# A change to a kernel

A Trainium2 kernel in raw Bass. Each change is traced through the code before it is run; then its result is given, and at the end why.

## The inputs

From the reference program:

~~~python
kernel_name = 'mk_lm_tower_d1_tok_ids1024_r4_bd1f98'
~~~

The reference program's inputs, by name, type and shape:

~~~text
x: int32 [32, 128]
L0_tok_emb0: float32 [5000, 256]
L0_tok_emb1: float32 [5000, 64]
L0_tok_emb2: float32 [40000, 16]
L0_tok_emb3: float32 [217735, 4]
L0_tok_proj0: float32 [256, 256]
L0_tok_proj1: float32 [256, 64]
L0_tok_proj2: float32 [256, 16]
L0_tok_proj3: float32 [256, 4]
L0_attn_W_kqv: float32 [256, 768]
L0_attn_b_kqv: float32 [768]
L0_attn_W_proj: float32 [256, 256]
L0_attn_b_proj: float32 [256]
L0_attn_slopes: float32 [16]
L0_ffn_gate_weight: float32 [32, 256]
L0_ffn_gate_up_proj: float32 [32, 384, 256]
L0_ffn_down_proj: float32 [32, 256, 192]
~~~

## The kernel

This version passes the check below. Parts that the changes do not touch are left out, as marked.

~~~python
import concourse.bass as bass
from concourse import mybir
from contextlib import ExitStack
def kernel_body(
    nc: bass.Bass,
    tokens: bass.AP,
    emb0: bass.AP,
    emb1: bass.AP,
    emb2: bass.AP,
    emb3: bass.AP,
    proj0: bass.AP,
    proj1: bass.AP,
    proj2: bass.AP,
    proj3: bass.AP,
    w_kqv: bass.AP,
    b_kqv: bass.AP,
    w_proj: bass.AP,
    b_proj: bass.AP,
    slopes: bass.AP,
    gate_weight: bass.AP,
    gate_up_proj: bass.AP,
    down_proj: bass.AP,
    out: bass.AP,
):
    fp32, bf16, i32 = mybir.dt.float32, mybir.dt.bfloat16, mybir.dt.int32
    ALU = mybir.AluOpType
    ACT = mybir.ActivationFunctionType
    AX = mybir.AxisListType
    P = 128
    NB, S = tokens.shape
    DM = emb0.shape[1]
    KC = DM // P
    NTOK = NB * S
    EMBS = [emb0, emb1, emb2, emb3]
    PROJS = [proj0, proj1, proj2, proj3]
    WIDTHS = [e.shape[1] for e in EMBS]
    STARTS = [sum(WIDTHS[:n]) for n in range(4)]
    FIRST_ID = [sum(e.shape[0] for e in EMBS[:n]) for n in range(4)]
    EW = sum(WIDTHS)
    ER = EW - KC * P
    H = slopes.shape[0]
    D = DM // H
    NC = 4
    HC = H // NC
    PAIRS = P // (2 * D)
    NE, F2, _ = gate_up_proj.shape
    F = F2 // 2
    F1 = F - P
    CAP = 256
    CC = CAP // P
    XW = DM + NE
    NEG = 1e30
    BIG = float(1 << 24)
    EPS = 1e-5
    QSCALE = -float(D) ** -0.5
    def head_of(c, j):
        return (j // 2) * 2 * PAIRS + 2 * c + j % 2
    xrow = nc.dram_tensor("xrow", (NTOK + CAP, XW), fp32).ap()
    counts_dram = nc.dram_tensor("counts_dram", (NB, NE, S), bf16).ap()
    ctx = ExitStack()
    with ctx:
        def sb(name, shape, dt=fp32):
            return ctx.enter_context(nc.sbuf_tensor(name, shape, dt))
        def pb(name, shape, dt=fp32):
            return ctx.enter_context(nc.psum_tensor(name, shape, dt))
        def sem(name):
            return ctx.enter_context(nc.semaphore(name))
        ident = sb("ident", [P, P])
        upper_f = sb("upper_f", [P, P])
        upper = sb("upper", [P, P], bf16)
        ones = sb("ones", [P, P], bf16)
        rel_i = sb("rel_i", [P, S], i32)
        rel = sb("rel", [P, S])
        bias_neg = sb("bias_neg", [P, NC, HC, S])
        slopes_b = sb("slopes_b", [P, H])
        slopes_n = sb("slopes_n", [P, H])
        minus_half = sb("minus_half", [P, 1])
        part_i = sb("part_i", [P, 1], i32)
        part_b = sb("part_b", [P, 1], i32)
        even = sb("even", [P, 1])
        odd = sb("odd", [P, 1])
        ids_rows = sb("ids_rows", [NB, S], i32)
        ids_f = sb("ids_f", [NB, S])
# ... lines 84 to 89 left out
        projT_r = sb("projT_r", [ER, DM])
# ... lines 91 to 99 left out
        wkqv = sb("wkqv", [P, KC, 3 * DM])
        wq = sb("wq", [P, KC, DM])
        wproj = sb("wproj", [P, KC, DM])
        zeros = sb("zeros", [P, CC, XW])
# ... lines 104 to 142 left out
        cum_p = sb("cum_p", [NB, NE, S], bf16)
        slot_i = sb("slot_i", [NB, CAP], i32)
        slot_row = sb("slot_row", [NB, CAP])
        seq_i = sb("seq_i", [NB, 1], i32)
        seq_col = sb("seq_col", [NB, 2], bf16)
        slotp_i = sb("slotp_i", [P, CC], i32)
        slotp = sb("slotp", [P, CC])
        spare = sb("spare", [P, CC])
        before = sb("before", [NB, 2, CAP])
        onehot = sb("onehot", [NB, 2, CAP], bf16)
# ... lines 153 to 163 left out
        gu = sb("gu", [P, 2, F2 // P, DM])
        dn = sb("dn", [P, 2, KC, F])
        guT = sb("guT", [P, 2, KC, F2])
# ... lines 167 to 172 left out
        bank = [pb(f"bank{n}", [P, 512]) for n in range(8)]
# ... lines 174 to 179 left out
        yT_ps, ln1T_ps = bank[5][:, 0:DM], bank[5][:, 0:DM]
        proj_ps = bank[6][:, 0:DM]
        logit_ps = bank[6][:, 256:256 + NE]
        cnt_ps = bank[6][0:NE, 384:384 + S]
        y_ps = bank[7][:, 0:H * (D + 1)].rearrange("p (h d) -> p h d", h=H)
        gate_ps, mixed_ps, up_ps = bank[0][:, 0:CAP], bank[1][:, 0:CAP], bank[2][:, 0:CAP]
        eo_ps = bank[3]
        guT_ps = bank[4:6]
        dnT_ps = bank[6]
        xgT_ps = bank[7]
        weights_in = sem("weights_in")
        ids_in = sem("ids_in")
        small_in = sem("small_in")
        pool_const = sem("pool_const")
        pool_step = sem("pool_step")
        ids_float = sem("ids_float")
        setup_T = sem("setup_T")
        dve_step = sem("dve_step")
        ids_ready = sem("ids_ready")
        setup_ready = sem("setup_ready")
        zeros_ready = sem("zeros_ready")
        spare_out = sem("spare_out")
        emb_clear = sem("emb_clear")
        idx_copied = sem("idx_copied")
        gathered = [sem(f"gathered{n}") for n in range(2)]
        embT_done = sem("embT_done")
# ... lines 206 to 252 left out
        cnt_copied = sem("cnt_copied")
        h1_out = [sem(f"h1_out{n}") for n in range(2)]
        row_out = [sem(f"row_out{n}") for n in range(2)]
        cnt_out = [sem(f"cnt_out{n}") for n in range(2)]
        cum_in = sem("cum_in")
        cum_clear = sem("cum_clear")
        p1_left = sem("p1_left")
        before_ready = sem("before_ready")
        onehot_ready = sem("onehot_ready")
        rows_done = sem("rows_done")
        count_ready = sem("count_ready")
        row_a = sem("row_a")
        row_b = sem("row_b")
        row_c = sem("row_c")
        rows_ready = sem("rows_ready")
# ... lines 268 to 270 left out
        gu_in = [sem(f"gu_in{n}") for n in range(2)]
        dn_in = [sem(f"dn_in{n}") for n in range(2)]
        guT_done = sem("guT_done")
        dnT_done = sem("dnT_done")
        wT_copied_act = sem("wT_copied_act")
        wT_copied_dve = sem("wT_copied_dve")
# ... lines 277 to 281 left out
        hT_ready = sem("hT_ready")
        eo_done = sem("eo_done")
        eo_ready = sem("eo_ready")
        added = [sem(f"added{n}") for n in range(2)]
        block = ctx.enter_context(nc.Block())
        AHEAD, BEHIND = 3, 3
        FULL_LO, FULL_HI = BEHIND + 3, NB - AHEAD - 1
        def steps(eng, step):
            for i in range(-AHEAD, FULL_LO):
                step(i, i % 2, lambda lag, i=i: 0 <= i + lag < NB)
            with eng.Fori(FULL_LO // 2, FULL_HI // 2) as t:
                for par in range(2):
                    step(2 * t + par, par, lambda lag: True)
            for i in range(FULL_HI, NB + BEHIND):
                step(i, i % 2, lambda lag, i=i: 0 <= i + lag < NB)
        def known(v):
            return isinstance(v, int)
        def wait(eng, s, v):
            if not known(v) or v > 0:
                eng.wait_ge(s, v)
        @block.sync
        def _(sp):
            sp.dma_start(ids_rows[:], tokens).then_inc(ids_in, 16)
            for n in range(4):
                sp.dma_start(proj_rows[:, :, STARTS[n]:STARTS[n] + WIDTHS[n]],
                             PROJS[n].rearrange("(c p) d -> p c d", p=P)).then_inc(small_in, 16)
            sp.dma_start(gate_rows[:], gate_weight).then_inc(small_in, 16)
            sp.dma_start(bias_rows[:], b_kqv.rearrange("(c p) -> c p", p=P)).then_inc(small_in, 16)
            sp.dma_start(slopes_b[:], slopes.partition_broadcast(P)).then_inc(small_in, 16)
            sp.dma_start(wkqv[:], w_kqv.rearrange("(c p) n -> p c n", p=P)).then_inc(weights_in, 16)
            sp.dma_start(wproj[:], w_proj.rearrange("(c p) n -> p c n", p=P)).then_inc(weights_in, 16)
            sp.dma_start(vbias[:], b_kqv[2 * DM:3 * DM].partition_broadcast(P)).then_inc(weights_in, 16)
            sp.dma_start(pbias[:], b_proj.partition_broadcast(P)).then_inc(weights_in, 16)
            sp.wait_ge(zeros_ready, 1)
            sp.dma_start(xrow[NTOK:NTOK + CAP, :].rearrange("(c p) w -> p c w", p=P), zeros[:]).then_inc(spare_out, 16)
            sp.dma_start(out[NTOK:NTOK + CAP, :].rearrange("(c p) w -> p c w", p=P),
                         zeros[:, :, 0:DM]).then_inc(spare_out, 16)
            def step(i, par, has):
                if has(-3):
                    b, p = i - 3, 1 - par
                    wait(sp, row_ready, b + 1)
                    sp.dma_start(xrow[bass.ds(b * S, S), :], xr[:, p, :]).then_inc(row_out[p], 16)
                if has(-1):
                    b, p = i - 1, 1 - par
                    wait(sp, h1_ready, b + 1)
                    sp.dma_start(out[bass.ds(b * S, S), :], h1[:, p, :]).then_inc(h1_out[p], 16)
                if has(-3):
                    b, p = i - 3, 1 - par
                    wait(sp, cnt_copied, b + 1)
                    sp.dma_start(counts_dram[bass.ds(b, 1), :, :].rearrange("b e s -> e (b s)"),
                                 cnt[:, p, :]).then_inc(cnt_out[p], 16)
            steps(sp, step)
            for n in range(2):
                sp.wait_ge(cnt_out[n], 16 * NB // 2)
            sp.dma_start(cum[:], counts_dram).then_inc(cum_in, 16)
            sp.wait_ge(cum_clear, 1)
            sp.dma_start(cum_p[1:NB, :, :], counts_dram[0:NB - 1, :, :]).then_inc(cum_in, 16)
            def load(e, p, t):
                if not (known(e) and e < 2):
                    wait(sp, guT_done, e - 1)
                    wait(sp, dnT_done, e - 1)
                rows = gate_up_proj[bass.ds(e, 1), :, :].rearrange("e (a f) h -> f (e a) h", a=2)
                sp.dma_start(gu[:, p, 0:3:2, :], rows[0:P, :, :]).then_inc(gu_in[p], 16)
                for a in range(2):
                    sp.dma_start(gu[a * F1:(a + 1) * F1, p, 1, :], rows[P:F, a, :]).then_inc(gu_in[p], 16)
                sp.dma_start(dn[:, p, :, :], down_proj[bass.ds(e, 1), :, :].rearrange("e (c p) f -> p (e c) f", p=P)
                             ).then_inc(dn_in[p], 16)
            load(0, 0, 0)
            load(1, 1, 0)
            with sp.Fori(1, NE // 2) as t:
                for p in range(2):
                    load(2 * t + p, p, t)
            for n in range(2):
                sp.wait_ge(added[n], 16 * CC * NE // 2)
        @block.gpsimd
        def _(pool):
# ... lines 358 to 364 left out
            nc.gpsimd.iota(slotp_i[:], pattern=[[P, CC]], base=0, channel_multiplier=1)
            pool.wait_ge(pool_step, 2)
            nc.gpsimd.affine_select(out=ident[:], in_=ident[:], compare_op=ALU.not_equal, fill=1.0, base=0,
                                    pattern=[[-1, P]], channel_multiplier=1)
            nc.gpsimd.affine_select(out=upper_f[:], in_=upper_f[:], compare_op=ALU.is_ge, fill=0.0, base=0,
                                    pattern=[[1, P]], channel_multiplier=-1).then_inc(pool_const, 1)
            def prepare_gather(b, p, t):
                wait(pool, embT_done, b - 1)
                wait(pool, gathered[p], 64 * t)
                nc.gpsimd.tensor_copy(idx[:, p, :], ids_all[:, bass.ds(b, 1), :].rearrange("p b n -> p (b n)")
                                      ).then_inc(idx_copied, 1)
                nc.gpsimd.memset(emb[:, p, :], 0.0).then_inc(emb_clear, 1)
                wait(pool, emb_clear, b + 1)
                wait(pool, idx_copied, b + 1)
            def gather(p):
                for n in range(4):
                    nc.gpsimd.indirect_dma_start(
                        out=emb[:, p, STARTS[n]:STARTS[n] + WIDTHS[n]], out_offset=None, in_=EMBS[n],
                        in_offset=bass.IndirectOffsetOnAxis(ap=idx[:, p, n:n + 1], axis=0),
                        bounds_check=EMBS[n].shape[0] - 1, oob_is_err=False).then_inc(gathered[p], 16)
            def step(i, par, has, t):
                if has(3):
                    prepare_gather(i + 3, 1 - par, t(3))
                if has(0):
                    b, p = i, par
                    wait(pool, h_copied, b + 1)
                    wait(pool, h1_ready, b - 1)
                    nc.gpsimd.tensor_tensor(hb[:, p, :], h_all[:, bass.ds(b, 1), :].rearrange("p b n -> p (b n)"),
                                            pbias[:], ALU.add).then_inc(hb_ready, 1)
                if has(3):
                    gather(1 - par)
                if has(2):
                    b, p = i + 2, par
                    wait(pool, var1_ready, b + 1)
                    nc.gpsimd.tensor_tensor(rs1[:, p, :], ve1[:, p, :], minus_half[:], ALU.pow).then_inc(rs1_ready, 1)
                if has(-1):
                    b, p = i - 1, 1 - par
                    wait(pool, var2_ready, b + 1)
                    nc.gpsimd.tensor_tensor(rs2[:, p, :], ve2[:, p, :], minus_half[:], ALU.pow).then_inc(rs2_ready, 1)
            pool.wait_ge(ids_ready, 1)
            pool.wait_ge(weights_in, 64)
            for i in range(-AHEAD, FULL_LO):
                step(i, i % 2, lambda lag, i=i: 0 <= i + lag < NB, lambda lag, i=i: (i + lag) // 2)
            with pool.Fori(FULL_LO // 2, FULL_HI // 2) as t:
                for par in range(2):
                    step(2 * t + par, par, lambda lag: True, lambda lag: t + (par + lag) // 2)
            for i in range(FULL_HI, NB + BEHIND):
                step(i, i % 2, lambda lag, i=i: 0 <= i + lag < NB, lambda lag, i=i: (i + lag) // 2)
            pool.wait_ge(spare_out, 32)
            for n in range(2):
                pool.wait_ge(row_out[n], 16 * NB // 2)
                pool.wait_ge(h1_out[n], 16 * NB // 2)
            def fetch(e, p, t):
                wait(pool, rows_ready, e + 1)
                wait(pool, xg_in[p], 16 * CC * t)
                wait(pool, xgT_done, e - 1)
                wait(pool, wcol_ready, e - 1)
                nc.gpsimd.tensor_copy(gidx[:, p, :], rows_all[:, bass.ds(e, 1), :].rearrange("p e c -> p (e c)")
                                      ).then_inc(gidx_copied, 1)
                pool.wait_ge(spare_out, 32)
                wait(pool, gidx_copied, e + 1)
                for c in range(CC):
                    nc.gpsimd.indirect_dma_start(
# ... lines 428 to 457 left out
        def _(act):
            def exps(i, p, c):
                wait(act, min_ready, NC * i + c + 1)
                for j in range(HC):
                    last = nc.scalar.activation(sc[:, p, c, j, :], sc[:, p, c, j, :], ACT.Exp,
                                                bias=mn[:, p, c, j:j + 1], scale=-1.0)
                last.then_inc(prob_ready, 1)
            def probT_copy(i, c):
                wait(act, probT_done, NC * i + c + 1)
                wait(act, pv_done, NC * i + c - 1)
                nc.scalar.copy(pT[:, c % 2, :, :], probT_ps[c % 2][:].rearrange("p (j s) -> p j s", j=HC)
                               ).then_inc(probT_copied, 1)
            def step(i, par, has):
                if has(2):
                    b, p = i + 2, par
                    wait(act, embT_done, b + 1)
                    nc.scalar.copy(embT[:, p, 0:KC * P], embT_ps[:, 0:KC * P])
                    nc.scalar.copy(embT[0:ER, p, KC * P:], embT_ps[0:ER, KC * P:(KC + 1) * P]).then_inc(embT_copied, 1)
                if has(0):
                    exps(i, par, 0)
                if has(-3):
                    b, p = i - 3, 1 - par
                    wait(act, nmax_ready, b + 1)
                    nc.scalar.activation(ex[:, p, :], logits[:, p, :], ACT.Exp, bias=nmax[:, p, :]).then_inc(ex_ready, 1)
                if has(2):
                    b = i + 2
                    wait(act, h_done, b + 1)
                    nc.scalar.copy(h_all[:, bass.ds(b, 1), :].rearrange("p b n -> p (b n)"), h_ps).then_inc(h_copied, 1)
                if has(0):
                    exps(i, par, 1)
                if has(1):
                    b, p = i + 1, 1 - par
                    wait(act, ln1T_done, b + 1)
                    nc.scalar.copy(ln1T[:, p, :], ln1T_ps).then_inc(ln1T_copied, 1)
                if has(0):
                    probT_copy(i, 0)
                if has(-1):
                    b, p = i - 1, 1 - par
                    wait(act, yT_done, b + 1)
                    nc.scalar.copy(yT[:, p, :], yT_ps).then_inc(yT_copied, 1)
                if has(0):
                    exps(i, par, 2)
                    probT_copy(i, 1)
                    exps(i, par, 3)
                    probT_copy(i, 2)
                if has(-2):
                    b, p = i - 2, par
                    wait(act, ln2T_done, b + 1)
                    nc.scalar.copy(ln2T[:, p, :], ln2T_ps).then_inc(ln2T_copied, 1)
                if has(0):
                    probT_copy(i, 3)
            steps(act, step)
            def weights(e, p):
                wait(act, guT_done, e + 1)
                nc.scalar.copy(guT[:, p, 0, :], guT_ps[0][:, 0:F2])
                wait(act, dnT_done, e + 1)
                nc.scalar.copy(dnT[:, p, 0, :], dnT_ps[:, 0:DM])
                nc.scalar.copy(dnT[0:F1, p, 1, :], dnT_ps[0:F1, DM:2 * DM]).then_inc(wT_copied_act, 1)
                wait(act, xgT_done, e + 1)
                nc.scalar.copy(xgT[:, p, :, :], xgT_ps[:].rearrange("p (c s) -> p c s", c=KC)).then_inc(xgT_copied, 1)
            def silus(e):
                wait(act, gate_done, 3 * e + 2)
                wait(act, hT_ready, e)
                nc.scalar.activation(silu_a[:], gate_ps, ACT.Silu)
                nc.scalar.activation(silu_b[:], mixed_ps[0:F1, :], ACT.Silu).then_inc(silu_ready, 1)
            weights(0, 0)
            silus(0)
# ... lines 525 to 534 left out
        def _(dve):
            v = nc.vector
            chain = [0]
            def link(ins):
                chain[0] += 1
                ins.then_inc(dve_step, 1)
                dve.wait_ge(dve_step, chain[0])
            v.memset(zeros[:], 0.0).then_inc(zeros_ready, 1)
            v.memset(ones[:], 1.0)
            v.memset(seen[:, 1, :], 0.0)
            v.memset(vv[:, :, :, D:D + 1], 1.0)
            v.memset(cum_p[:], 0.0).then_inc(cum_clear, 1)
            dve.wait_ge(ids_in, 16)
            v.tensor_copy(ids_f[:], ids_rows[:]).then_inc(ids_float, 1)
            dve.wait_ge(pool_const, 1)
            v.tensor_copy(upper[:], upper_f[:])
            v.tensor_copy(rel[:], rel_i[:])
            v.tensor_copy(slot_row[:], slot_i[:])
            v.memset(seq_col[:, 1:2], 1.0)
            v.tensor_copy(seq_col[:, 0:1], seq_i[:])
            v.tensor_copy(slotp[:], slotp_i[:])
            v.tensor_scalar(spare[:], slotp_i[:], float(NTOK - P), None, ALU.add)
            link(v.tensor_scalar(part_b[:], part_i[:], D, None, ALU.bitwise_and))
            link(v.tensor_scalar(even[:], part_b[:], 0.0, None, ALU.is_equal))
            v.tensor_scalar(odd[:], even[:], -1.0, 1.0, ALU.mult, ALU.add)
            dve.wait_ge(setup_T, 1)
            link(v.tensor_copy(ids_t[:], bank[3][:, 0:NB]))
            for n in range(4):
                v.tensor_scalar(low[:, n, :], ids_t[:], float(FIRST_ID[n]), BIG, ALU.is_lt, ALU.mult)
                last = v.tensor_scalar(shifted[:, n, :], ids_t[:], -float(FIRST_ID[n]), None, ALU.add)
            link(last)
            v.tensor_tensor(ids_all[:].rearrange("p b n -> p n b"), low[:], shifted[:], ALU.add).then_inc(ids_ready, 1)
            dve.wait_ge(setup_T, 2)
            v.tensor_copy(projT[:], bank[0][:].rearrange("p (c n) -> p c n", c=KC))
            v.tensor_copy(projT_r[:], bank[1][0:ER, 0:DM])
            v.tensor_copy(gateT[:], bank[2][:, 0:KC * NE].rearrange("p (c n) -> p c n", c=KC))
            link(v.tensor_copy(bias_t[:], bank[2][:, 128:128 + 3 * KC]))
            v.tensor_scalar(qbias[:], bias_t[:, KC:2 * KC], QSCALE, None, ALU.mult)
            v.tensor_scalar(kbias_even[:], bias_t[:, 0:KC], even[:], None, ALU.mult)
            v.tensor_scalar(kbias_odd[:], bias_t[:, 0:KC], odd[:], None, ALU.mult)
            dve.wait_ge(weights_in, 64)
            v.tensor_scalar(wq[:], wkqv[:, :, DM:2 * DM], QSCALE, None, ALU.mult)
            link(v.tensor_scalar(slopes_n[:], slopes_b[:], -1.0, None, ALU.mult))
            for c in range(NC):
                for j in range(HC):
                    n = head_of(c, j)
                    last = v.tensor_scalar(bias_neg[:, c, j, :], rel[:], slopes_n[:, n:n + 1], None, ALU.mult)
            link(last)
            link(v.tensor_scalar(rel[:], rel[:], 0.0, NEG, ALU.is_gt, ALU.mult))
            for c in range(NC):
                for j in range(HC):
                    last = v.tensor_tensor(bias_neg[:, c, j, :], bias_neg[:, c, j, :], rel[:], ALU.add)
            last.then_inc(setup_ready, 1)
            dve.wait_ge(setup_ready, 1)
            def scores(i, p, c):
                n = NC * i + c
                wait(dve, score_done, n + 1)
                if c == 0:
                    wait(dve, pv_done, NC * (i - 1))
                v.tensor_tensor(sc[:, p, c, :, :], score_ps[c % 2][:].rearrange("p (j s) -> p j s", j=HC),
                                bias_neg[:, c, :, :], ALU.add).then_inc(score_read, 1)
                wait(dve, score_read, n + 1)
                v.tensor_reduce(mn[:, p, c, :], sc[:, p, c, :, :], axis=AX.X, op=ALU.min).then_inc(min_ready, 1)
            def variance(st, mv, ve, b, mv_done, var_ready):
                v.bn_aggr(mv, st).then_inc(mv_done, 1)
                wait(dve, mv_done, b + 1)
                v.tensor_scalar(ve, mv[:, 1:2], EPS, None, ALU.add).then_inc(var_ready, 1)
            def step(i, par, has, t):
                if has(0):
                    scores(i, par, 0)
                    wait(dve, v_done, i + 1)
                    wait(dve, pv_done, NC * (i - 1))
                    v.tensor_tensor(vv[:, par, :, 0:D], v_ps.rearrange("p (h d) -> p h d", h=H),
                                    vbias[:].rearrange("p (h d) -> p h d", h=H), ALU.add).then_inc(v_ready, 1)
                if has(-3):
                    b, p = i - 3, 1 - par
# ... lines 611 to 685 left out
                if has(-3):
                    b, p = i - 3, 1 - par
                    wait(dve, cnt_done, b + 1)
                    wait(dve, cnt_out[p], 16 * t(-3))
                    v.tensor_scalar(cnt[:, p, :], cnt_ps, float(CAP), None, ALU.min).then_inc(cnt_copied, 1)
                if has(-1):
                    b, p = i - 1, 1 - par
                    wait(dve, rs2_ready, b + 1)
                    wait(dve, row_out[p], 16 * t(-1))
                    v.tensor_scalar(xr[:, p, 0:DM], h1[:, p, :], mv2[:, p, 0:1], rs2[:, p, :],
                                    ALU.subtract, ALU.mult).then_inc(ln2_ready, 1)
            for i in range(-AHEAD, FULL_LO):
                step(i, i % 2, lambda lag, i=i: 0 <= i + lag < NB, lambda lag, i=i: (i + lag) // 2)
            with dve.Fori(FULL_LO // 2, FULL_HI // 2) as t:
                for par in range(2):
                    step(2 * t + par, par, lambda lag: True, lambda lag: t + (par + lag) // 2)
            for i in range(FULL_HI, NB + BEHIND):
                step(i, i % 2, lambda lag, i=i: 0 <= i + lag < NB, lambda lag, i=i: (i + lag) // 2)
            dve.wait_ge(cum_in, 32)
            def spread(e, p):
                wait(dve, onehot_ready, e - 1)
                v.tensor_scalar(before[:, p, :], slot_row[:], cum_p[:, bass.ds(e, 1), S - 1:S].rearrange("b e s -> b (e s)"),
                                None, ALU.is_lt).then_inc(before_ready, 1)
                wait(dve, before_ready, e + 1)
                wait(dve, rows_done, e - 1)
                v.scalar_tensor_tensor(onehot[:, p, :], slot_row[:],
                                       cum[:, bass.ds(e, 1), S - 1:S].rearrange("b e s -> b (e s)"),
                                       before[:, p, :], ALU.is_lt, ALU.subtract).then_inc(onehot_ready, 1)
            cumrow_ps = eo_ps[:, 0:CC * S].rearrange("p (c s) -> p c s", c=CC)
            base_ps = eo_ps[:, CC * S:CC * S + 2 * CC].rearrange("p (c k) -> p c k", c=CC)
            def number(e, p):
                wait(dve, rows_done, e + 1)
                for c in range(CC):
                    v.tensor_scalar(le[:, p, c, :], cumrow_ps[:, c, :], slotp[:, c:c + 1], None, ALU.is_le, ALU.add,
                                    accum_out=nle[:, p, c:c + 1])
                v.tensor_tensor(t_a[:, p, :], base_ps[:, :, 1], spare[:], ALU.mult).then_inc(row_a, 1)
                wait(dve, row_a, e + 1)
                v.tensor_tensor(t_b[:, p, :], spare[:], t_a[:, p, :], ALU.subtract).then_inc(row_b, 1)
                v.tensor_tensor(t_c[:, p, :], base_ps[:, :, 0], nle[:, p, :], ALU.add).then_inc(row_c, 1)
                wait(dve, row_b, e + 1)
                wait(dve, row_c, e + 1)
                v.tensor_tensor(rows_all[:, bass.ds(e, 1), :].rearrange("p e c -> p (e c)"), t_b[:, p, :], t_c[:, p, :],
                                ALU.add).then_inc(rows_ready, 1)
            def weights(e, p):
                wait(dve, guT_done, e + 1)
                v.tensor_copy(guT[:, p, 1, :], guT_ps[1][:, 0:F2]).then_inc(wT_copied_dve, 1)
            def take_weights(e, p, t):
                wait(dve, xg_in[p], 16 * CC * (t + 1))
                wait(dve, eo_ready, e - 1)
                v.tensor_copy(wcol[:, p, :], xg[:, p, :, bass.ds(e + DM, 1)].rearrange("p c o -> p (c o)")
                              ).then_inc(wcol_ready, 1)
            def gates(e):
                wait(dve, silu_ready, e + 1)
                wait(dve, gate_done, 3 * e + 3)
                wait(dve, eo_done, e)
                v.tensor_tensor(hT_a[:], silu_a[:], up_ps, ALU.mult)
                v.tensor_tensor(hT_b[:], silu_b[:], mixed_ps[F1:P, :], ALU.mult).then_inc(hT_ready, 1)
            def weigh(e, p, t):
                wait(dve, eo_done, e + 1)
                wait(dve, wcol_ready, e + 1)
                wait(dve, added[p], 16 * CC * t)
                for c in range(CC):
                    last = v.tensor_scalar(eo[:, p, c, :], eo_ps[:, c * DM:(c + 1) * DM], wcol[:, p, c:c + 1], None,
                                           ALU.mult)
                last.then_inc(eo_ready, 1)
            spread(0, 0)
            number(0, 0)
            spread(1, 1)
            number(1, 1)
            weights(0, 0)
            take_weights(0, 0, 0)
            def expert(e, p, t, ids, more):
                if ids:
                    spread(e + 2, p)
                gates(e)
                if ids:
                    number(e + 2, p)
                if more:
                    weights(e + 1, 1 - p)
                    take_weights(e + 1, 1 - p, t + p)
                weigh(e, p, t)
# ... lines 767 to 774 left out
        def _(pe):
            mm, tr = nc.tensor.matmul, nc.tensor.transpose
            pe.wait_ge(pool_const, 1)
            pe.wait_ge(ids_float, 1)
            tr(bank[3][:, 0:NB], ids_f[:], ident[0:NB, 0:NB]).then_inc(setup_T, 1)
            pe.wait_ge(small_in, 16 * 7)
            for c in range(KC):
                for r in range(KC):
                    tr(bank[0][:, c * DM + r * P:c * DM + (r + 1) * P], proj_rows[:, r, c * P:(c + 1) * P], ident[:])
            for r in range(KC):
                tr(bank[1][0:ER, r * P:(r + 1) * P], proj_rows[:, r, KC * P:EW], ident[:])
                tr(bank[2][:, r * NE:(r + 1) * NE], gate_rows[:, r * P:(r + 1) * P], ident[0:NE, 0:NE])
            tr(bank[2][:, 128:128 + 3 * KC], bias_rows[:], ident[0:3 * KC, 0:3 * KC]).then_inc(setup_T, 1)
            pe.wait_ge(setup_ready, 1)
            def transposed(dst, src, done):
                for c in range(KC):
                    last = tr(dst[:, c * P:(c + 1) * P], src[:, c * P:(c + 1) * P], ident[:])
                last.then_inc(done, 1)
            def score(i, p, c):
                n = NC * i + c
                if c == 0:
                    wait(pe, qk_ready, i + 1)
                wait(pe, score_read, n - 1)
                if c == 1:
                    wait(pe, v_ready, i + 1)
                rows = slice(2 * D * c, 2 * D * (c + 1))
                for r in range(KC):
                    last = mm(score_ps[c % 2][:, r * 2 * S:(r + 1) * 2 * S], qT[rows, p, r, :],
                              kT[rows, p, r, :, :].rearrange("p a s -> p (a s)"), start=True, stop=True)
                last.then_inc(score_done, 1)
            def probT(i, p, c):
                n = NC * i + c
                wait(pe, prob_ready, n + 1)
                wait(pe, probT_copied, n - 1)
                for j in range(HC):
                    last = tr(probT_ps[c % 2][:, j * S:(j + 1) * S], sc[:, p, c, j, :], ident[:])
                last.then_inc(probT_done, 1)
            def pv(i, p, c):
                if c == 0:
                    wait(pe, v_ready, i + 1)
                    wait(pe, y_ready, i)
                wait(pe, probT_copied, NC * i + c + 1)
                for j in range(HC):
                    n = head_of(c, j)
                    last = mm(y_ps[:, n, :], pT[:, c % 2, j, :], vv[:, p, n, :], start=True, stop=True)
                last.then_inc(pv_done, 1)
            def qk(i, par, n, w):
                b, p = i + 1, 1 - par
                if n == 0:
                    wait(pe, ln1T_copied, b + 1)
                    wait(pe, score_read, NC * b - 1)
                for r in range(KC):
                    o = (n * KC + r) * S
                    for c in range(KC):
                        last = mm(bank[0][:, o:o + S], w[:, c, r * P:(r + 1) * P],
                                  ln1T[:, p, c * P:(c + 1) * P], start=(c == 0), stop=(c == KC - 1))
                if n == 1:
                    last.then_inc(qk_done, 1)
            def step(i, par, has, t):
# ... lines 834 to 903 left out
                if has(-3):
                    b, p = i - 3, 1 - par
                    wait(pe, seen_ready, b + 1)
                    wait(pe, cnt_copied, b)
                    wait(pe, logit_copied, b + 1)
                    wait(pe, h1_ready, min(b + 3, NB) if known(b) else b + 3)
                    mm(cnt_ps, mask[:, p, :], upper[:], start=True, stop=False)
                    mm(cnt_ps, seen[:, 1 - p, :], ones[:], start=False, stop=True).then_inc(cnt_done, 1)
                if has(-2):
                    b, p = i - 2, par
                    wait(pe, ln2T_copied, b + 1)
                    wait(pe, logit_copied, b)
                    wait(pe, cnt_copied, b - 1)
                    wait(pe, h1_ready, min(b + 2, NB) if known(b) else b + 2)
                    for c in range(KC):
                        last = mm(logit_ps, ln2T[:, p, c * P:(c + 1) * P], gateT[:, c, :], start=(c == 0), stop=(c == KC - 1))
                    last.then_inc(logit_done, 1)
            for i in range(-AHEAD, FULL_LO):
                step(i, i % 2, lambda lag, i=i: 0 <= i + lag < NB, lambda lag, i=i: (i + lag) // 2)
            with pe.Fori(FULL_LO // 2, FULL_HI // 2) as t:
                for par in range(2):
                    step(2 * t + par, par, lambda lag: True, lambda lag: t + (par + lag) // 2)
            for i in range(FULL_HI, NB + BEHIND):
                step(i, i % 2, lambda lag, i=i: 0 <= i + lag < NB, lambda lag, i=i: (i + lag) // 2)
            pe.wait_ge(cnt_copied, NB)
            pe.wait_ge(cum_in, 32)
            def rows(e, p):
                wait(pe, onehot_ready, e + 1)
                wait(pe, rows_ready, e)
                wait(pe, eo_ready, e - 2)
                for c in range(CC):
                    mm(eo_ps[:, c * S:(c + 1) * S], onehot[:, p, c * P:(c + 1) * P],
                       cum[:, bass.ds(e, 1), :].rearrange("b e s -> b (e s)"), start=True, stop=True)
                for c in range(CC):
                    o = CC * S + 2 * c
                    last = mm(eo_ps[:, o:o + 2], onehot[:, p, c * P:(c + 1) * P], seq_col[:], start=True, stop=True)
                last.then_inc(rows_done, 1)
            def weightsT(e, p, t):
                wait(pe, gu_in[p], 48 * (t + 1))
                wait(pe, wT_copied_act, e)
                wait(pe, wT_copied_dve, e)
                for c in range(KC):
                    for m in range(F2 // P):
                        last = tr(guT_ps[c][:, m * P:(m + 1) * P], gu[:, p, m, c * P:(c + 1) * P], ident[:])
                last.then_inc(guT_done, 1)
                wait(pe, dn_in[p], 16 * (t + 1))
                for c in range(KC):
                    tr(dnT_ps[:, c * P:(c + 1) * P], dn[:, p, c, 0:P], ident[:])
                    last = tr(dnT_ps[0:F1, DM + c * P:DM + (c + 1) * P], dn[:, p, c, P:F], ident[:])
                last.then_inc(dnT_done, 1)
            def tokensT(e, p, t):
                wait(pe, xg_in[p], 16 * CC * (t + 1))
                for k in range(KC):
                    for c in range(CC):
                        last = tr(xgT_ps[:, k * CAP + c * P:k * CAP + (c + 1) * P], xg[:, p, c, k * P:(k + 1) * P], ident[:])
                last.then_inc(xgT_done, 1)
            def gate_up(e, p):
                wait(pe, wT_copied_act, e + 1)
                wait(pe, wT_copied_dve, e + 1)
                wait(pe, xgT_copied, e + 1)
                for m, dst in enumerate((gate_ps, mixed_ps, up_ps)):
                    for k in range(KC):
                        last = mm(dst, guT[:, p, k, m * P:(m + 1) * P], xgT[:, p, k, :], start=(k == 0), stop=(k == KC - 1))
                    last.then_inc(gate_done, 1)
            def down(e, p):
                wait(pe, hT_ready, e + 1)
                wait(pe, eo_ready, e)
                wait(pe, rows_ready, min(e + 3, NE) if known(e) else e + 3)
                for c in range(CC):
                    cs = slice(c * P, (c + 1) * P)
                    o = eo_ps[:, c * DM:(c + 1) * DM]
                    mm(o, hT_a[:, cs], dnT[:, p, 0, :], start=True, stop=False)
                    last = mm(o, hT_b[:, cs], dnT[0:F1, p, 1, :], start=False, stop=True)
                last.then_inc(eo_done, 1)
            rows(0, 0)
            rows(1, 1)
            weightsT(0, 0, 0)
            tokensT(0, 0, 0)
            def expert(e, p, t, ids, more):
                gate_up(e, p)
                if ids:
                    rows(e + 2, p)
                if more:
                    weightsT(e + 1, 1 - p, t + p)
                    tokensT(e + 1, 1 - p, t + p)
                down(e, p)
            for p in range(2):
                expert(p, p, 0, True, True)
            with pe.Fori(1, NE // 2 - 1) as t:
                for p in range(2):
# ... lines 994 to 996 left out
_INS = ['x', 'L0_tok_emb0', 'L0_tok_emb1', 'L0_tok_emb2', 'L0_tok_emb3', 'L0_tok_proj0', 'L0_tok_proj1', 'L0_tok_proj2',
        'L0_tok_proj3', 'L0_attn_W_kqv', 'L0_attn_b_kqv', 'L0_attn_W_proj', 'L0_attn_b_proj', 'L0_attn_slopes',
        'L0_ffn_gate_weight', 'L0_ffn_gate_up_proj', 'L0_ffn_down_proj']
_SPARE = 256
def kernel(**inputs):
# ... lines 1002 to 1007 left out
    for name in _INS:
        a = _np.ascontiguousarray(inputs[name])
        arrays[f"in_{name}_dram"] = a
        args.append(nc.dram_tensor(f"in_{name}_dram", a.shape, _mybir.dt.from_np(a.dtype), kind="ExternalInput").ap())
    nb, s = inputs['x'].shape
    dm = inputs['L0_tok_emb0'].shape[1]
    args.append(nc.dram_tensor("out_0_dram", (nb * s + _SPARE, dm), _mybir.dt.float32, kind="ExternalOutput").ap())
# ... lines 1015 to 1018 left out
~~~

## The check

Each version is built for the chip and then run in the instruction-level simulator with its race detector on. The run must end, and the outputs must be finite and agree with the reference within bounds. A version can fail by a data race, a semaphore race, a deadlock, NaN or inf, wrong values, a read of memory that it has not written, or a refusal by the build. The simulator fills memory that was never written with NaN and refuses most reads of bytes that still belong to an earlier tile. The race detector takes semaphore waits and drains, with what follows from them, as order. Queue order serves between TensorE's matmuls and transposes, except in the row-tile case below; on another engine it does not order a compute instruction's write after an earlier compute instruction's read, whatever the distance. It also counts as data races, when nothing orders them, two engines on one PSUM bank and 32-partition quadrant, reads included; two matmuls from different row tiles of one tiling mode into one bank and quadrant; and two Pool instructions in which different Q7 cores both read or both write the same 16 partitions, the cores being counted from each operand's start partition. A wait on an engine's compute instruction covers its earlier compute instructions. Most reads of SBUF or PSUM bytes last written under another tensor's name are refused, padding included.

## Change 1, to the kernel above

~~~diff
--- before.py
+++ after.py
@@ -71,6 +71,7 @@
         ones = sb("ones", [P, P], bf16)
         rel_i = sb("rel_i", [P, S], i32)
         rel = sb("rel", [P, S])
+        later = sb("later", [P, S])
         bias_neg = sb("bias_neg", [P, NC, HC, S])
         slopes_b = sb("slopes_b", [P, H])
         slopes_n = sb("slopes_n", [P, H])
@@ -183,6 +184,8 @@
         cnt_ps = bank[6][0:NE, 384:384 + S]
         y_ps = bank[7][:, 0:H * (D + 1)].rearrange("p (h d) -> p h d", h=H)
         gate_ps, mixed_ps, up_ps = bank[0][:, 0:CAP], bank[1][:, 0:CAP], bank[2][:, 0:CAP]
+        cumrow_ps = bank[2][:, CAP:CAP + CC * S].rearrange("p (c s) -> p c s", c=CC)
+        base_ps = bank[1][:, CAP:CAP + 2 * CC].rearrange("p (c k) -> p c k", c=CC)
         eo_ps = bank[3]
         guT_ps = bank[4:6]
         dnT_ps = bank[6]
@@ -196,6 +199,7 @@
         setup_T = sem("setup_T")
         dve_step = sem("dve_step")
         ids_ready = sem("ids_ready")
+        proj_ready = sem("proj_ready")
         setup_ready = sem("setup_ready")
         zeros_ready = sem("zeros_ready")
         spare_out = sem("spare_out")
@@ -256,7 +260,7 @@
         cnt_out = [sem(f"cnt_out{n}") for n in range(2)]
         cum_in = sem("cum_in")
         cum_clear = sem("cum_clear")
-        p1_left = sem("p1_left")
+        slots_ready = sem("slots_ready")
         before_ready = sem("before_ready")
         onehot_ready = sem("onehot_ready")
         rows_done = sem("rows_done")
@@ -316,6 +320,18 @@
             sp.dma_start(xrow[NTOK:NTOK + CAP, :].rearrange("(c p) w -> p c w", p=P), zeros[:]).then_inc(spare_out, 16)
             sp.dma_start(out[NTOK:NTOK + CAP, :].rearrange("(c p) w -> p c w", p=P),
                          zeros[:, :, 0:DM]).then_inc(spare_out, 16)
+            def load(e, p, t):
+                if not (known(e) and e < 2):
+                    wait(sp, guT_done, e - 1)
+                    wait(sp, dnT_done, e - 1)
+                rows = gate_up_proj[bass.ds(e, 1), :, :].rearrange("e (a f) h -> f (e a) h", a=2)
+                sp.dma_start(gu[:, p, 0:3:2, :], rows[0:P, :, :]).then_inc(gu_in[p], 16)
+                for a in range(2):
+                    sp.dma_start(gu[a * F1:(a + 1) * F1, p, 1, :], rows[P:F, a, :]).then_inc(gu_in[p], 16)
+                sp.dma_start(dn[:, p, :, :], down_proj[bass.ds(e, 1), :, :].rearrange("e (c p) f -> p (e c) f", p=P)
+                             ).then_inc(dn_in[p], 16)
+            load(0, 0, 0)
+            load(1, 1, 0)
             def step(i, par, has):
                 if has(-3):
                     b, p = i - 3, 1 - par
@@ -334,20 +350,7 @@
             for n in range(2):
                 sp.wait_ge(cnt_out[n], 16 * NB // 2)
             sp.dma_start(cum[:], counts_dram).then_inc(cum_in, 16)
-            sp.wait_ge(cum_clear, 1)
             sp.dma_start(cum_p[1:NB, :, :], counts_dram[0:NB - 1, :, :]).then_inc(cum_in, 16)
-            def load(e, p, t):
-                if not (known(e) and e < 2):
-                    wait(sp, guT_done, e - 1)
-                    wait(sp, dnT_done, e - 1)
-                rows = gate_up_proj[bass.ds(e, 1), :, :].rearrange("e (a f) h -> f (e a) h", a=2)
-                sp.dma_start(gu[:, p, 0:3:2, :], rows[0:P, :, :]).then_inc(gu_in[p], 16)
-                for a in range(2):
-                    sp.dma_start(gu[a * F1:(a + 1) * F1, p, 1, :], rows[P:F, a, :]).then_inc(gu_in[p], 16)
-                sp.dma_start(dn[:, p, :, :], down_proj[bass.ds(e, 1), :, :].rearrange("e (c p) f -> p (e c) f", p=P)
-                             ).then_inc(dn_in[p], 16)
-            load(0, 0, 0)
-            load(1, 1, 0)
             with sp.Fori(1, NE // 2) as t:
                 for p in range(2):
                     load(2 * t + p, p, t)
@@ -402,8 +405,9 @@
                     wait(pool, var2_ready, b + 1)
                     nc.gpsimd.tensor_tensor(rs2[:, p, :], ve2[:, p, :], minus_half[:], ALU.pow).then_inc(rs2_ready, 1)
             pool.wait_ge(ids_ready, 1)
-            pool.wait_ge(weights_in, 64)
             for i in range(-AHEAD, FULL_LO):
+                if i == 0:
+                    pool.wait_ge(weights_in, 64)
                 step(i, i % 2, lambda lag, i=i: 0 <= i + lag < NB, lambda lag, i=i: (i + lag) // 2)
             with pool.Fori(FULL_LO // 2, FULL_HI // 2) as t:
                 for par in range(2):
@@ -506,6 +510,8 @@
                     nc.scalar.copy(ln2T[:, p, :], ln2T_ps).then_inc(ln2T_copied, 1)
                 if has(0):
                     probT_copy(i, 3)
+            act.wait_ge(zeros_ready, 1)
+            nc.scalar.copy(cum_p[0:1, :, :], zeros[0:1, 0, 0:S].unsqueeze(1).to_broadcast([1, NE, S])).then_inc(cum_clear, 1)
             steps(act, step)
             def weights(e, p):
                 wait(act, guT_done, e + 1)
@@ -539,24 +545,15 @@
                 chain[0] += 1
                 ins.then_inc(dve_step, 1)
                 dve.wait_ge(dve_step, chain[0])
+            dve.wait_ge(ids_in, 16)
+            v.tensor_copy(ids_f[:], ids_rows[:]).then_inc(ids_float, 1)
             v.memset(zeros[:], 0.0).then_inc(zeros_ready, 1)
             v.memset(ones[:], 1.0)
             v.memset(seen[:, 1, :], 0.0)
             v.memset(vv[:, :, :, D:D + 1], 1.0)
-            v.memset(cum_p[:], 0.0).then_inc(cum_clear, 1)
-            dve.wait_ge(ids_in, 16)
-            v.tensor_copy(ids_f[:], ids_rows[:]).then_inc(ids_float, 1)
             dve.wait_ge(pool_const, 1)
             v.tensor_copy(upper[:], upper_f[:])
-            v.tensor_copy(rel[:], rel_i[:])
-            v.tensor_copy(slot_row[:], slot_i[:])
-            v.memset(seq_col[:, 1:2], 1.0)
-            v.tensor_copy(seq_col[:, 0:1], seq_i[:])
-            v.tensor_copy(slotp[:], slotp_i[:])
-            v.tensor_scalar(spare[:], slotp_i[:], float(NTOK - P), None, ALU.add)
-            link(v.tensor_scalar(part_b[:], part_i[:], D, None, ALU.bitwise_and))
-            link(v.tensor_scalar(even[:], part_b[:], 0.0, None, ALU.is_equal))
-            v.tensor_scalar(odd[:], even[:], -1.0, 1.0, ALU.mult, ALU.add)
+            link(v.tensor_copy(rel[:], rel_i[:]))
             dve.wait_ge(setup_T, 1)
             link(v.tensor_copy(ids_t[:], bank[3][:, 0:NB]))
             for n in range(4):
@@ -564,27 +561,26 @@
                 last = v.tensor_scalar(shifted[:, n, :], ids_t[:], -float(FIRST_ID[n]), None, ALU.add)
             link(last)
             v.tensor_tensor(ids_all[:].rearrange("p b n -> p n b"), low[:], shifted[:], ALU.add).then_inc(ids_ready, 1)
+            v.tensor_scalar(later[:], rel[:], 0.0, NEG, ALU.is_gt, ALU.mult)
+            link(v.tensor_scalar(part_b[:], part_i[:], D, None, ALU.bitwise_and))
+            link(v.tensor_scalar(even[:], part_b[:], 0.0, None, ALU.is_equal))
+            v.tensor_scalar(odd[:], even[:], -1.0, 1.0, ALU.mult, ALU.add)
+            dve.wait_ge(small_in, 16 * 7)
+            link(v.tensor_scalar(slopes_n[:], slopes_b[:], -1.0, None, ALU.mult))
             dve.wait_ge(setup_T, 2)
             v.tensor_copy(projT[:], bank[0][:].rearrange("p (c n) -> p c n", c=KC))
-            v.tensor_copy(projT_r[:], bank[1][0:ER, 0:DM])
+            v.tensor_copy(projT_r[:], bank[1][0:ER, 0:DM]).then_inc(proj_ready, 1)
             v.tensor_copy(gateT[:], bank[2][:, 0:KC * NE].rearrange("p (c n) -> p c n", c=KC))
             link(v.tensor_copy(bias_t[:], bank[2][:, 128:128 + 3 * KC]))
             v.tensor_scalar(qbias[:], bias_t[:, KC:2 * KC], QSCALE, None, ALU.mult)
             v.tensor_scalar(kbias_even[:], bias_t[:, 0:KC], even[:], None, ALU.mult)
             v.tensor_scalar(kbias_odd[:], bias_t[:, 0:KC], odd[:], None, ALU.mult)
-            dve.wait_ge(weights_in, 64)
-            v.tensor_scalar(wq[:], wkqv[:, :, DM:2 * DM], QSCALE, None, ALU.mult)
-            link(v.tensor_scalar(slopes_n[:], slopes_b[:], -1.0, None, ALU.mult))
             for c in range(NC):
                 for j in range(HC):
                     n = head_of(c, j)
-                    last = v.tensor_scalar(bias_neg[:, c, j, :], rel[:], slopes_n[:, n:n + 1], None, ALU.mult)
-            link(last)
-            link(v.tensor_scalar(rel[:], rel[:], 0.0, NEG, ALU.is_gt, ALU.mult))
-            for c in range(NC):
-                for j in range(HC):
-                    last = v.tensor_tensor(bias_neg[:, c, j, :], bias_neg[:, c, j, :], rel[:], ALU.add)
-            last.then_inc(setup_ready, 1)
+                    v.scalar_tensor_tensor(bias_neg[:, c, j, :], rel[:], slopes_n[:, n:n + 1], later[:], ALU.mult, ALU.add)
+            dve.wait_ge(weights_in, 64)
+            v.tensor_scalar(wq[:], wkqv[:, :, DM:2 * DM], QSCALE, None, ALU.mult).then_inc(setup_ready, 1)
             dve.wait_ge(setup_ready, 1)
             def scores(i, p, c):
                 n = NC * i + c
@@ -701,6 +697,16 @@
                     step(2 * t + par, par, lambda lag: True, lambda lag: t + (par + lag) // 2)
             for i in range(FULL_HI, NB + BEHIND):
                 step(i, i % 2, lambda lag, i=i: 0 <= i + lag < NB, lambda lag, i=i: (i + lag) // 2)
+            def weights(e, p):
+                wait(dve, guT_done, e + 1)
+                v.tensor_copy(guT[:, p, 1, :], guT_ps[1][:, 0:F2]).then_inc(wT_copied_dve, 1)
+            v.tensor_copy(slot_row[:], slot_i[:])
+            v.memset(seq_col[:, 1:2], 1.0)
+            v.tensor_copy(seq_col[:, 0:1], seq_i[:])
+            v.tensor_copy(slotp[:], slotp_i[:])
+            v.tensor_scalar(spare[:], slotp_i[:], float(NTOK - P), None, ALU.add).then_inc(slots_ready, 1)
+            dve.wait_ge(slots_ready, 1)
+            weights(0, 0)
             dve.wait_ge(cum_in, 32)
             def spread(e, p):
                 wait(dve, onehot_ready, e - 1)
@@ -711,8 +717,6 @@
                 v.scalar_tensor_tensor(onehot[:, p, :], slot_row[:],
                                        cum[:, bass.ds(e, 1), S - 1:S].rearrange("b e s -> b (e s)"),
                                        before[:, p, :], ALU.is_lt, ALU.subtract).then_inc(onehot_ready, 1)
-            cumrow_ps = eo_ps[:, 0:CC * S].rearrange("p (c s) -> p c s", c=CC)
-            base_ps = eo_ps[:, CC * S:CC * S + 2 * CC].rearrange("p (c k) -> p c k", c=CC)
             def number(e, p):
                 wait(dve, rows_done, e + 1)
                 for c in range(CC):
@@ -726,9 +730,6 @@
                 wait(dve, row_c, e + 1)
                 v.tensor_tensor(rows_all[:, bass.ds(e, 1), :].rearrange("p e c -> p (e c)"), t_b[:, p, :], t_c[:, p, :],
                                 ALU.add).then_inc(rows_ready, 1)
-            def weights(e, p):
-                wait(dve, guT_done, e + 1)
-                v.tensor_copy(guT[:, p, 1, :], guT_ps[1][:, 0:F2]).then_inc(wT_copied_dve, 1)
             def take_weights(e, p, t):
                 wait(dve, xg_in[p], 16 * CC * (t + 1))
                 wait(dve, eo_ready, e - 1)
@@ -752,7 +753,6 @@
             number(0, 0)
             spread(1, 1)
             number(1, 1)
-            weights(0, 0)
             take_weights(0, 0, 0)
             def expert(e, p, t, ids, more):
                 if ids:
@@ -785,7 +785,7 @@
                 tr(bank[1][0:ER, r * P:(r + 1) * P], proj_rows[:, r, KC * P:EW], ident[:])
                 tr(bank[2][:, r * NE:(r + 1) * NE], gate_rows[:, r * P:(r + 1) * P], ident[0:NE, 0:NE])
             tr(bank[2][:, 128:128 + 3 * KC], bias_rows[:], ident[0:3 * KC, 0:3 * KC]).then_inc(setup_T, 1)
-            pe.wait_ge(setup_ready, 1)
+            pe.wait_ge(proj_ready, 1)
             def transposed(dst, src, done):
                 for c in range(KC):
                     last = tr(dst[:, c * P:(c + 1) * P], src[:, c * P:(c + 1) * P], ident[:])
@@ -919,6 +919,8 @@
                         last = mm(logit_ps, ln2T[:, p, c * P:(c + 1) * P], gateT[:, c, :], start=(c == 0), stop=(c == KC - 1))
                     last.then_inc(logit_done, 1)
             for i in range(-AHEAD, FULL_LO):
+                if i == -1:
+                    pe.wait_ge(setup_ready, 1)
                 step(i, i % 2, lambda lag, i=i: 0 <= i + lag < NB, lambda lag, i=i: (i + lag) // 2)
             with pe.Fori(FULL_LO // 2, FULL_HI // 2) as t:
                 for par in range(2):
@@ -926,17 +928,15 @@
             for i in range(FULL_HI, NB + BEHIND):
                 step(i, i % 2, lambda lag, i=i: 0 <= i + lag < NB, lambda lag, i=i: (i + lag) // 2)
             pe.wait_ge(cnt_copied, NB)
-            pe.wait_ge(cum_in, 32)
             def rows(e, p):
                 wait(pe, onehot_ready, e + 1)
                 wait(pe, rows_ready, e)
-                wait(pe, eo_ready, e - 2)
+                wait(pe, hT_ready, e - 1)
                 for c in range(CC):
-                    mm(eo_ps[:, c * S:(c + 1) * S], onehot[:, p, c * P:(c + 1) * P],
+                    mm(cumrow_ps[:, c, :], onehot[:, p, c * P:(c + 1) * P],
                        cum[:, bass.ds(e, 1), :].rearrange("b e s -> b (e s)"), start=True, stop=True)
                 for c in range(CC):
-                    o = CC * S + 2 * c
-                    last = mm(eo_ps[:, o:o + 2], onehot[:, p, c * P:(c + 1) * P], seq_col[:], start=True, stop=True)
+                    last = mm(base_ps[:, c, :], onehot[:, p, c * P:(c + 1) * P], seq_col[:], start=True, stop=True)
                 last.then_inc(rows_done, 1)
             def weightsT(e, p, t):
                 wait(pe, gu_in[p], 48 * (t + 1))
@@ -961,6 +961,8 @@
                 wait(pe, wT_copied_act, e + 1)
                 wait(pe, wT_copied_dve, e + 1)
                 wait(pe, xgT_copied, e + 1)
+                wait(pe, hT_ready, e)
+                wait(pe, rows_ready, min(e + 2, NE) if known(e) else e + 2)
                 for m, dst in enumerate((gate_ps, mixed_ps, up_ps)):
                     for k in range(KC):
                         last = mm(dst, guT[:, p, k, m * P:(m + 1) * P], xgT[:, p, k, :], start=(k == 0), stop=(k == KC - 1))
@@ -968,23 +970,24 @@
             def down(e, p):
                 wait(pe, hT_ready, e + 1)
                 wait(pe, eo_ready, e)
-                wait(pe, rows_ready, min(e + 3, NE) if known(e) else e + 3)
                 for c in range(CC):
                     cs = slice(c * P, (c + 1) * P)
                     o = eo_ps[:, c * DM:(c + 1) * DM]
                     mm(o, hT_a[:, cs], dnT[:, p, 0, :], start=True, stop=False)
                     last = mm(o, hT_b[:, cs], dnT[0:F1, p, 1, :], start=False, stop=True)
                 last.then_inc(eo_done, 1)
+            weightsT(0, 0, 0)
+            pe.wait_ge(cum_in, 32)
             rows(0, 0)
             rows(1, 1)
-            weightsT(0, 0, 0)
             tokensT(0, 0, 0)
             def expert(e, p, t, ids, more):
                 gate_up(e, p)
+                if more:
+                    weightsT(e + 1, 1 - p, t + p)
                 if ids:
                     rows(e + 2, p)
                 if more:
-                    weightsT(e + 1, 1 - p, t + p)
                     tokensT(e + 1, 1 - p, t + p)
                 down(e, p)
             for p in range(2):
~~~

### Trace

**Step 1. Hunks in order.**
- New SBUF `later` [128, S]; `cumrow_ps` moves to bank 2 from column 256, and `base_ps` to bank 1 columns 256 to 259.
- New semaphores `proj_ready` and `slots_ready`; `p1_left` goes.
- SP: `load(0)` and `load(1)` move ahead of the token loop; the wait on `cum_clear` goes.
- Pool: `weights_in` is waited on at i == 0.
- ACT: it writes `cum_p[0:1]` from `zeros` before its loop.
- DVE: setup is reordered, `bias_neg` is made by one `scalar_tensor_tensor`, and slot constants and `weights(0, 0)` move after the loop.
- PE: it waits on `proj_ready` first and on `setup_ready` at i == -1. `rows` uses banks 1 and 2 and waits on `hT_ready`. `gate_up` gains two waits, `down` loses one, and `weightsT` precedes `rows`.

**Step 2. DVE setup.** Is every operand finished before its reader? `link(v.tensor_copy(rel[:], rel_i[:]))` follows `pool_const`, which covers the earlier iotas. `later` is read after three further `link` waits, each covering it. `odd` is covered by `link` on `slopes_n`. `slopes_b` needs seven `small_in` transfers: four projections, gate, bias and slopes, and 16 × 7 = 112 agrees. The fused form computes rel·(−slope) + later, the old sum, and `rel` is no longer overwritten. All its inputs are in SBUF from partition 0. Closed by `link`.

**Step 3. `setup_ready`.** It now hangs on the `wq` scaling, issued after all `bias_neg` writes. A wait on it covers those, and DVE takes it before its steps. `weights_in` precedes the scaling, so PE inherits `wkqv` and `wproj`. No gap here.

**Step 4. PE starting early.** At i = -3 and -2 PE can reach only lags 2 and 3, that is, embedding transposes and the h product. The first reads gathered rows and the second reads `projT` and `projT_r`; `proj_ready` sits on the `projT_r` copy and covers `projT`. Lag 1, with `wq` and `wkqv`, begins at i = -1, where `pe.wait_ge(setup_ready, 1)` stands.
Could PE write bank 2 at i = -2 while DVE still copies `gateT` and `bias_t` from it? The definitions of `embT_ps` and `h_ps` are left out, as is part of PE's step. The printed lines put qk in bank 0. Score c = 1 waits for `v_ready`, which suggests v in bank 1, and banks 5 to 7 have printed uses. Nothing printed places the embedding tiles in bank 2. This stays a residual doubt.

**Step 5. Start-up cycles.** Pool needs `ids_ready`, which DVE gives after `setup_T` 1. DVE then needs `setup_T` 2, which PE gives without waiting on Pool. PE's wait at i = -1 needs DVE and the weights DMAs only. Pool's first `pbias` read is `has(0)` at i = 0, behind the moved wait. ACT waits for `zeros_ready`, which needs only `ids_in`. No cycle.

**Step 6. `cum_p`.** Who writes partition 0 before `spread` reads it? ACT's copy does, and `cum_clear` now has no waiter. The copy is ACT's first work. Later ACT instructions raise `probT_copied`; PE's `pv` waits on that and raises `pv_done`; DVE's `scores` waits on `pv_done`. DVE is therefore ordered after the copy before it reaches `spread`. The SP DMA writes partitions 1 to NB−1, disjoint from ACT's, and `cum_in` 32 covers it. The source is `zeros[0:1, 0, 0:S]`, behind `zeros_ready`. Order is inherited, not missing.

**Step 7. Early loads.** `gu` and `dn` are separate allocations, and e = 0, 1 never had waits. Each load gives 48 on `gu_in[p]`, matching `48 * (t + 1)`. Load 2 waits for one `guT_done` and one `dnT_done`, as before. Closed.

**Step 8. `weightsT(0)` before `cum_in`.** It writes banks 4, 5 and 6. In bank 6, `cnt_copied` NB covers the counts, `logit_copied` the logits, and `h1_ready` NB the projection. In bank 5, the last yT read precedes the projection; and `ln2T_copied`, for `ln2T_ps`, whose bank is not printed, precedes the last logit matmul. `h_copied` feeds `hb_ready` and so the h1 chain. DVE's `weights(0, 0)` needs only `guT_done`, and PE needs nothing DVE does after it. `cum` itself is read in `rows(0)`, after `pe.wait_ge(cum_in, 32)`. No trouble.

**Step 9. Bank sharing with the MLP.** The Trainium skill's PSUM page says two engines on one bank and quadrant collide even at disjoint columns, so the new layout must serialise completely.
- Does `rows(2)` meet ACT or DVE reading banks 1 and 2 for expert 0? It waits for `hT_ready` 1, from the second multiply of `gates(0)`, which itself waits for `silu_ready` 1. Both readers are finished. It also waits for `rows_ready` 2, so number(1) has finished.
- Does `gate_up(1)` meet number(2)? It waits for `rows_ready` 3, the end of number(2), and `hT_ready` 1.
- `gate_up(0)` waits for `rows_ready` 2, past both first numbers.
- A middle trip, e = 4: `rows(6)` waits for `hT_ready` 5, and `gate_up(5)` for `rows_ready` 7.
- The last: `gate_up(NE-2)` and `gate_up(NE-1)` use min(e+2, NE) = NE, the final value.
Column widths: with CAP = 256 and S = 128, cumrow takes 256 to 511, exactly the bank.

**Step 10. Flags.** The same page says `start` clears written-bits over the whole bank. Can a `rows` matmul cut an open group? Each `gate_up` group closes before `rows` is issued, and each rows matmul is a single start-and-stop. Data already there is kept. No group is open.

**Step 11. Bank 3.** `down` lost its `rows_ready` wait, but `rows` no longer writes bank 3; `eo_ready` e still guards the previous `weigh`. `onehot` reuse keeps `wait(dve, rows_done, e - 1)`. Nothing lost.

**Step 12. Expert-loop cycles.** For e = 0: `weightsT(1)` needs `wT_copied_act` 1 and `wT_copied_dve` 1, given before `gate_up(0)`. `rows(2)` needs `onehot_ready` 3, and spread(2) comes before gates(0) on DVE, needing `rows_done` 1. Number(2) needs `rows_done` 3 and precedes `weights(1)`, which PE does not need until `weightsT(2)`. `tokensT(1)` needs `fetch(1)`, with `rows_ready` 2 already given. No instruction waits on itself.

**Step 13. Late constants.** `slot_row`, `seq_col`, `slotp` and `spare` are covered by `slots_ready` before `spread`; PE sees `seq_col` through `onehot_ready`. `later` adds 512 bytes per partition.

**Step 14. Weighing.** No printed line leaves an access open. The riskiest new one is `rows` beside the MLP tiles in banks 1 and 2, closed by `wait(pe, hT_ready, e - 1)` and the `rows_ready` wait in `gate_up`. The unseen embedding bank is the remaining doubt. A pass is forecast.

Verdict before the run: it passes the check (chance of passing: 85 in 100).

### Result

The version passed the check.

## Why change 1 passed

A near version failed with a data race:

~~~text
PsumBankConflict: PSUM bank conflict (core 0): DVE READ(bank6) and the earlier PE WRITE(bank6) both use PSUM bank 6, partitions 0-31, and nothing orders them: the earlier instruction is PE instruction #2196 and engine DVE is only synchronized with PE instructions through #2186.
Prior Instruction I-4186 :  PE Matmult out=[dt.float32@bank6_set+384:[[512, 64], [1, 128]]] in=[dt.float32@ident_set:[[128, 128], [1, 128]], dt.float32@dn_set+320:[[768, 128], [1, 64]]] start_tensor_calc=True stop_tensor_calc=True is_transpose=True tile_size=(128, 64) tile_position=(0, 0)  update:S[dnT_done]++1
[cut]
~~~

From that version to this one:

~~~diff
--- before.py
+++ after.py
@@ -928,4 +928,5 @@
             for i in range(FULL_HI, NB + BEHIND):
                 step(i, i % 2, lambda lag, i=i: 0 <= i + lag < NB, lambda lag, i=i: (i + lag) // 2)
+            pe.wait_ge(cnt_copied, NB)
             def rows(e, p):
                 wait(pe, onehot_ready, e + 1)
~~~

The fragile place is the start of the expert phase. Change 1 puts `weightsT(0, 0, 0)` before `pe.wait_ge(cum_in, 32)`, and its `dnT_ps` transposes write bank 6, which also holds `cnt_ps`. The line that keeps it right is `pe.wait_ge(cnt_copied, NB)`: `cnt_copied` is raised by the DVE instruction that reads `cnt_ps`, so its last read ends before PE writes the bank again.

The near version lacks only that line. Its message names the write: out `bank6_set+384`, in `dn_set+320`, update `dnT_done`. That is the second chunk, DM + P = 256 + 128 and F + P = 192 + 128. The DVE read is not printed. `weightsT(0)` issues 6 + 4 = 10 transposes, ending at #2196, so #2186, through which DVE knew PE, is the last count matmul. A read made after DVE waited for that matmul, and covered by `cnt_copied` NB, is the last `cnt_ps` read.

The old kernel had a second cover: `cum_in` follows `cnt_out`, which follows `cnt_copied`, and `weightsT(0)` came after that wait. Omitting only the `cnt_copied` wait there is not run.

The deciding rule, from the message and the Trainium skill's PSUM page, is that two engines on one bank and quadrant must be ordered, disjoint columns or not. The page reports a hardware error and wrong data on trn2, so the near version's race is harmful there.

The trace in hindsight. The forecast was right. Step 8 decided it with "`cnt_copied` NB covers the counts", though step 14 ranked another access riskiest.

False: step 1, "slot constants and `weights(0, 0)` move after the loop"; `weights(0, 0)` already stood after the loop and moves ahead of the `cum_in` wait. Step 2, "three further `link` waits"; there are four (`part_b`, `even`, `slopes_n`, `bias_t`). Step 8, "PE needs nothing DVE does after it"; `rows(0, 0)` needs `onehot_ready` 1, raised after `weights(0, 0)`; only `weightsT(0)` needs nothing. Step 12, "which PE does not need until `weightsT(2)`"; `gate_up(1)` already waits for `wT_copied_dve` 2.

Step 4's placement of v and the embedding tiles was a guess over left-out lines. Step 5's "without waiting on Pool" holds only after `pe.wait_ge(pool_const, 1)`, which Pool satisfies before it waits for `ids_ready`. Step 8 names bank 4 but gives no printed reader for it, the bank of `ln2T_ps` is not printed, and its projection and h chains also pass through left-out lines. The pass settles these doubts for the checker only.

To carry over. When work that writes a shared PSUM bank is moved ahead of a wait, check that another wait still covers the last reader of every tile in that bank, as `cnt_copied` does for bank 6 here.
